# A change to a kernel

A Trainium2 kernel in raw Bass. Each change is traced through the code before it is run; then its result is given, and at the end why.

## The inputs

From the reference program:

~~~python
kernel_name = 'mk_perceiver_d1_seqx_r2_0f4abe'
~~~

The reference program's inputs, by name, type and shape:

~~~text
x: float32 [16, 64, 512]
ctx_1024: float32 [16, 512, 512]
L0_xattn_Wq: float32 [512, 512]
L0_xattn_bq: float32 [512]
L0_xattn_Wk: float32 [512, 512]
L0_xattn_bk: float32 [512]
L0_xattn_Wv: float32 [512, 512]
L0_xattn_bv: float32 [512]
L0_attn_x_proj_w: float32 [1024, 512]
L0_attn_dt_proj_w: float32 [1024, 512]
L0_attn_dt_proj_b: float32 [1024]
L0_attn_A_log: float32 [1024, 16]
L0_attn_D: float32 [1024]
L0_attn_B_proj_w: float32 [16, 512]
L0_attn_C_proj_w: float32 [16, 512]
L0_attn_conv_w: float32 [1024, 1, 4]
L0_attn_conv_b: float32 [1024]
L0_attn_out_proj_w: float32 [512, 1024]
L0_ffn_gate_weight: float32 [16, 512]
L0_ffn_e_bias: float32 [16]
L0_ffn_gate_proj: float32 [16, 256, 512]
L0_ffn_up_proj: float32 [16, 256, 512]
L0_ffn_down_proj: float32 [16, 512, 256]
~~~

## The kernel

This version passes the check below. Parts that the changes do not touch are left out, as marked.

~~~python
from contextlib import ExitStack
import concourse.bass as bass
from concourse import mybir
# ... lines 4 to 9 stand in the diff
DC = D // P
T = 64
NB = 16
S_CTX = 512
KEYS = S_CTX // 2
KC = KEYS // P
G = 4
GB = NB // G
# ... lines 18 to 27 stand in the diff
Q = H * TI
QB = Q // P
DI = 1024
NBK = DI // P
NS = 16
SW = NBK * GT
TAPS = 4
E = 16
TOPK = 4
# ... lines 37 to 42 stand in the diff
C_BV = C_BQ + DC
C_DTB = C_BV + DC
C_CW = C_DTB + NBK
C_CB = C_CW + NBK * TAPS
C_D = C_CB + NBK
C_A = C_D + NBK
C_BK = C_A + NBK * NS
C_EB = C_BK + DC * H
C_T4 = C_EB + E
# ... lines 52 to 131 stand in the diff
        sw_in = sem("small_w_in")
        wq_in = sem("wq_in")
        wk_in = sem("wk_in")
        wv_in = sem("wv_in")
        ctxT_in = [sem(f"ctx_t_in{s}") for s in range(2)]
        ctxN_in = [sem(f"ctx_n_in{s}") for s in range(2)]
# ... lines 138 to 144 stand in the diff
        act_step = sem("act_step")
        dve_step = sem("dve_step")
        aexp = sem("a_exp")
# ... lines 148 to 151 left out
        nrm_rdy = sem("norm_ready")
        a_full = sem("bankA_full")
        a_free = sem("bankA_free")
        d_full = sem("bankD_full")
        d_free = sem("bankD_free")
# ... lines 157 to 167 left out
        sp_rdy = sem("softplus_ready")
        tanh_rdy = sem("tanh_ready")
        dl_rdy = sem("delta_ready")
# ... lines 171 to 190 stand in the diff
            return NORM_A + n // NU * GROUP_A + DC + DC * DC + 2 * (n % NU + 1)
        block = es.enter_context(nc.Block())
        @block.sync
        def _(sp):
            def load_ctx_t(n):
                if n < G * NU:
                    if n >= 2:
                        sp.wait_ge(s_full, n - 1)
                    sp.dma_start(ctxT[n % 2], ctx_t[n // 2, n % 2].rearrange("(c p) k -> p c k", p=P))\
                      .then_inc(ctxT_in[n % 2], 16)
            def load_ctx_n(n):
                if n < G * NU:
# ... lines 203 to 205 left out
                    sp.dma_start(ctxN[n % 2], rows[n % 2]).then_inc(ctxN_in[n % 2], 16)
            def load_proj(g):
                sp.wait_ge(x1_rdy, g + 1)
                sp.dma_start(xp, xp_t.rearrange("(c p) n -> p c n", p=P)).then_inc(xpw_in, 16)
                sp.dma_start(dtw, dt_t.rearrange("(c p) n -> p c n", p=P)).then_inc(dtw_in, 16)
            def store_bc(g):
                sp.wait_ge(bc_rdy, g + 1)
                sp.dma_start(bc_dram[g], bcT).then_inc(bc_out, 16)
                sp.wait_ge(bc_out, 16 * (g + 1))
            def load_bc(k):
                if k >= 2:
# ... lines 217 to 236 stand in the diff
            sp.dma_start(wq, wq_t.rearrange("(c p) e -> p c e", p=P)).then_inc(wq_in, 16)
            sp.dma_start(wkt, wk.rearrange("(c p) e -> p c e", p=P)).then_inc(wk_in, 16)
            load_ctx_t(0)
            load_ctx_t(1)
            load_ctx_n(0)
            sp.dma_start(wv, wv_t.rearrange("(c p) e -> p c e", p=P)).then_inc(wv_in, 16)
            sp.dma_start(xs[:, NT:, :], x_v[:, NT:, :]).then_inc(xr_in, 16)
            sp.dma_start(bcw, bc_t.rearrange("(c p) e -> p c e", p=P)).then_inc(sw_in, 16)
            sp.dma_start(gwt, gate_t.rearrange("(c p) e -> p c e", p=P)).then_inc(sw_in, 16)
            sp.dma_start(ow, ow_t.rearrange("(k p) d -> p k d", p=P)).then_inc(ow_in, 16)
# ... lines 247 to 253 left out
            for g in range(G - 1):
                for s in range(LEAD):
                    load_bc(g * NS + s + 2)
                for k in range(NU):
# ... lines 258 to 260 left out
                    load_bc(g * NS + LEAD + k + 2)
                load_proj(g + 1)
                for s in range(LEAD + NU + 2, NS):
                    load_bc(g * NS + s)
# ... lines 265 to 280 stand in the diff
            ja, jd, norms = Count(), Count(), Count()
            def job_a():
                if ja.n >= 2:
                    pe.wait_ge(a_free, ja.n - 1)
                ja.n += 1
                return bank[6 + (ja.n - 1) % 2]
            def job_d():
                if jd.n >= 2:
                    pe.wait_ge(d_free, jd.n - 1)
                jd.n += 1
                return bank[4 + (jd.n - 1) % 2]
# ... lines 292 to 300 stand in the diff
                    mm.then_inc(a_full, 1)
            def attn_prep(g):
                if g == 0:
                    pe.wait_ge(wq_in, 16)
                pe.wait_ge(a_free, ja.n)
                for m in range(DC):
                    b = job_a()
                    for c in range(DC):
                        mm = pe.matmul(b[:, 0:GT], wq[:, c, m * P:(m + 1) * P], xT[:, c, :],
                                       start=(c == 0), stop=(c == DC - 1))
                    mm.then_inc(a_full, 1)
                pe.wait_ge(a_free, ja.n)
                b = job_d()
                for m in range(DC):
                    mm = pe.matmul(b[0:H, 0:GT], par[:, C_BK + m * H:C_BK + (m + 1) * H], qT[:, m, :],
# ... lines 316 to 366 left out
            def attention(g):
# ... lines 368 to 388 left out
                for t in range(NT):
                    b = job_d()
                    for m in range(DC):
                        mm = pe.transpose(b[:, m * P:(m + 1) * P], qT[:, m, t * P:(t + 1) * P], ident)
                    mm.then_inc(d_full, 1)
            def projections(g):
# ... lines 395 to 398 left out
                for c in range(DC):
                    mm = pe.matmul(b[0:2 * NS, 0:GT], bcw[:, c, :], xT[:, c, :], start=(c == 0), stop=(c == DC - 1))
                mm.then_inc(a_full, 1)
                for w, landed in ((xp, xpw_in), (dtw, dtw_in)):
                    pe.wait_ge(landed, 16 * (g + 1))
                    for k in range(0, NBK, 2):
                        b = job_a()
                        for kk in range(2):
                            for c in range(DC):
                                mm = pe.matmul(b[:, kk * GT:(kk + 1) * GT], w[:, c, (k + kk) * P:(k + kk + 1) * P],
                                               xT[:, c, :], start=(c == 0), stop=(c == DC - 1))
                        mm.then_inc(a_full, 1)
# ... lines 411 to 418 stand in the diff
                    for k in range(NBK):
# ... lines 420 to 466 stand in the diff
            attention(0)
            norm_transposes(0, NT, 2)
            projections(0)
            norm_transposes(NT, NT, 0)
            for g in range(G - 1):
                attention(g + 1)
                norm_transposes(0, NT, 2 if g + 2 < G else 1)
                projections(g + 1)
# ... lines 475 to 485 stand in the diff
            def step(ins):
                chain.n += 1
                ins.then_inc(act_step, 1)
                act.wait_ge(act_step, chain.n)
            def job_a():
                ja.n += 1
                act.wait_ge(a_full, ja.n)
                return bank[6 + (ja.n - 1) % 2]
            def norm_std(n):
                norms.n += 1
                act.wait_ge(var_rdy, norms.n)
# ... lines 497 to 503 stand in the diff
                for m in range(DC):
                    b = job_a()
                    o = qT[:, m, :].rearrange("p (b two i) -> p b i two", two=2, i=TI)
                    act.activation(o, b[:, 0:GT].rearrange("p (b i two) -> p b i two", two=2, i=TI), ACT.Identity,
                                   bias=par[:, C_BQ + m:C_BQ + m + 1], scale=DH ** -0.5).then_inc(a_free, 1)
# ... lines 509 to 580 left out
            def scan_decay(g, j, first=0, end=NBK):
                n = g * NS + j
                if j == 0 and first == 0:
                    act.wait_ge(dl_rdy, g + 1)
                if n >= 2 and first == 0:
                    act.wait_ge(scan_rd, n - 1)
                for k in range(first, end):
                    c = C_A + k * NS + j
                    ins = act.activation(dA[n % 2][:, k * GT:(k + 1) * GT], dlt[g % 2][:, k, :], ACT.Exp,
                                         scale=par[:, c:c + 1])
                if end == NBK:
                    ins.then_inc(da_rdy, 1)
            def attention_units(g):
                for k in range(NU):
                    n = g * NU + k
                    exps(n)
                    if g > 0:
                        scan_decay(g - 1, LEAD + k + 2, 0, NBK // 2)
                    normalise(n)
                    if k >= 1:
                        keep_ctx(k - 1)
                    if g > 0:
# ... lines 603 to 618 stand in the diff
                norm_copy(xT, NT)
                proj_bc(g)
                for k in range(0, NBK, 2):
# ... lines 622 to 641 left out
            for g in range(G - 1):
                scan_decay(g, 0)
                scan_decay(g, 1)
                attn_prep(g + 1)
                attention_units(g + 1)
                attn_end()
# ... lines 648 to 663 stand in the diff
            def step(ins):
                chain.n += 1
                ins.then_inc(dve_step, 1)
                dve.wait_ge(dve_step, chain.n)
            def job_d():
                jd.n += 1
                dve.wait_ge(d_full, jd.n)
                return bank[4 + (jd.n - 1) % 2]
            def norm(tile0, n, slot):
                tiles = [xs[:, tile0 + t, :] for t in range(n)]
                for t in range(n):
                    step(dve.bn_stats(st_[:, 6 * t:6 * t + 6], tiles[t]))
                for t in range(n):
                    ins = dve.bn_aggr(mv[:, t, :], st_[:, 6 * t:6 * t + 6])
                norms.n += 1
                ins.then_inc(var_rdy, 1)
                dve.wait_ge(std_rdy, norms.n)
                step(dve.reciprocal(rstd[:, 0:n], rstd[:, 0:n]))
                for t in range(n):
                    ins = dve.tensor_scalar(nrm[:, slot + t, :], tiles[t], mv[:, t, 0:1], rstd[:, t:t + 1],
                                            ALU.subtract, ALU.mult)
                ins.then_inc(nrm_rdy, 1)
                dve.wait_ge(nrm_rdy, norms.n)
# ... lines 687 to 699 left out
            def add_tiles(g):
                for t in range(NT):
                    b = job_d()
                    tile = xs[:, g * NT + t, :]
                    dve.tensor_tensor(tile, tile, b[:, :], ALU.add).then_inc(d_free, 1)
                dve.wait_ge(d_free, jd.n)
# ... lines 706 to 730 left out
            def y_start(g):
                for k in range(NBK):
                    ins = dve.tensor_scalar(acc[:, k, :], th_tmp[:, k * GT:(k + 1) * GT], par[:, C_D + k:C_D + k + 1],
                                            0.5, ALU.mult, ALU.mult)
                step(ins)
                first = dlt[g % 2].rearrange("p k (b t) -> p (k b) t", t=T)[:, :, 0:1]
                dve.memset(first, RESET).then_inc(dl_rdy, 1)
                dve.wait_ge(dl_rdy, g + 1)
            def invert_sums(n):
# ... lines 740 to 787 stand in the diff
                dve.tensor_tensor(m[2], x0, x1, ALU.add)
                step(dve.tensor_tensor(m[3], x2, x3, ALU.add))
# ... lines 790 to 835 stand in the diff
                ins = dve.memset(xi[s][:, :, 0:TAPS - 1], 0.0)
            ins.then_inc(pad_rdy, 1)
            dve.wait_ge(par_in, 16)
            step(dve.tensor_scalar(par[:, C_BQ:C_BQ + DC], par[:, C_BQ:C_BQ + DC], DH ** -0.5, None, ALU.mult))
# ... lines 840 to 856 left out
            for g in range(G - 1):
# ... lines 858 to 867 left out
                dve.nop().then_inc(x1_rdy, 1)
# ... lines 869 to 871 left out
                for k in range(0, NBK, 2):
                    if LEAD + NU + 1 + k // 2 < NS:
                        scan_step(g, LEAD + NU + 1 + k // 2)
                    conv(g + 1, k)
# ... lines 876 to 886 stand in the diff
    from concourse.bass_utils import run_bass_kernel_spmd
    a = {k: np.asarray(v) for k, v in inputs.items()}
    def cols(v, n):
# ... lines 890 to 894 left out
    tie = [np.broadcast_to(np.tril(np.ones((n, n), np.float32), -1).reshape(1, -1), (P, n * n)) for n in (NG, E)]
# ... lines 896 to 900 left out
    ctx = a["ctx_1024"]
# ... lines 902 to 915 left out
    for name, v in data.items():
        v = np.ascontiguousarray(v)
        arrays[f"in_{name}"] = v
        args.append(nc.dram_tensor(f"in_{name}", v.shape, F32, kind="ExternalInput").ap())
    args.append(nc.dram_tensor("bc_scratch", (G, 2 * NS, GT), F32, kind="Internal").ap())
    args.append(nc.dram_tensor("out_0", (G * GT, D), F32, kind="ExternalOutput").ap())
# ... lines 922 to 924 left out
~~~

## The check

Each version is built for the chip and then run in the instruction-level simulator with its race detector on. The run must end, and the outputs must be finite and agree with the reference within bounds. A version can fail by a data race, a semaphore race, a deadlock, NaN or inf, wrong values, a read of memory that it has not written, or a refusal by the build. The simulator fills memory that was never written with NaN and refuses most reads of bytes that still belong to an earlier tile.

## Change 1, to the kernel above

~~~diff
--- before.py
+++ after.py
@@ -4,6 +4,7 @@
 ALU = mybir.AluOpType
 ACT = mybir.ActivationFunctionType
 F32 = mybir.dt.float32
+F32R = mybir.dt.float32r
 AX_X = mybir.AxisListType.X
 P = 128
 D = 512
@@ -18,10 +19,6 @@
 GT = GB * T
 NT = GT // P
 NU = 2 * GB
-HALVES = 2
-HG = G // HALVES
-HT = HG * GT
-HNT = HT // P
 TI = T // 2
 H = 8
 DH = D // H
@@ -37,6 +34,13 @@
 I = 256
 IC = I // P
 NG = 4
+PIECES = 3
+CA = G - 1
+JA = E * CA
+JOBS = JA + E
+SCAN_JOBS = 40
+OUT_JOB = SCAN_JOBS + 2
+BK_PER_NORM = 512 // (NT * P)
 EPS = 1e-5
 RESET = 1e30
 C_BQ = 0
@@ -52,80 +56,107 @@
 C_T16 = C_T4 + NG * NG
 C_ID = C_T16 + E * E
 C_END = C_ID + P
+def job(j):
+    return (j // CA, j // CA, j % CA) if j < JA else (E + j - JA, j - JA, G - 1)
+def first_job(c):
+    return c if c < CA else JA
+def x_item(j):
+    return j + 2 * min(j + 1, CA) + (2 if j >= JA else 0)
+def y_item(j):
+    return j + (1 if j >= OUT_JOB else 0)
+def split_at(k):
+    f = CA * k if k < E else JA + k - E
+    if k == 0:
+        return (-1, -1, -1)
+    if k <= E:
+        return (max(f - 4, -1), f - 3, f - 2)
+    return (f - 2, f - 2, f - 1)
+SPLITS = {}
+for _k in range(2 * E):
+    for _p, _j in enumerate(split_at(_k)):
+        SPLITS.setdefault(_j, []).append((_k, _p))
+SCAN_PARTS = 4
+def scan_parts(j):
+    return [(q // SCAN_PARTS, q % SCAN_PARTS) for q in range(NS * SCAN_PARTS)
+            if q * SCAN_JOBS // (NS * SCAN_PARTS) == j]
 def perceiver_block(nc, x, ctx_t, ctx_n, wq_t, wk, wv_t, xp_t, dt_t, bc_t, ow_t, gate_t,
                     eg_t, eu_t, ed_t, params, bc_dram, out):
     with ExitStack() as es:
-        def sb(name, cols):
-            return es.enter_context(nc.sbuf_tensor(name, [P, cols], F32))
+        def sb(name, cols, dtype=F32, stack=es):
+            return stack.enter_context(nc.sbuf_tensor(name, [P, cols], dtype))
         def sem(name):
             return es.enter_context(nc.semaphore(name))
         xs_ = sb("x_tokens", G * NT * D)
         xs = xs_[:, :].rearrange("p (n d) -> p n d", d=D)
-        nrm_ = sb("normed", HNT * D)
+        nrm_ = sb("normed", 2 * NT * D)
         nrm = nrm_[:, :].rearrange("p (n d) -> p n d", d=D)
         sb8 = nrm_[0:H, 0:NU * Q].rearrange("p (u h i) -> p u h i", u=NU, h=H)
         bcT = nrm_[0:2 * NS, 0:GT]
-        lg, sc, sfc, gs = (nrm_[:, 1024 + k * HNT * E:1024 + (k + 1) * HNT * E] for k in range(4))
-        comb_ = sb("comb", HNT * E)
+        comb_ = sb("comb", G * NT * E)
         xT_ = sb("normed_t", DC * GT)
         xT = xT_[:, :].rearrange("p (c t) -> p c t", c=DC)
-        qT_ = sb("q_t", DC * GT)
-        qT = qT_[:, :].rearrange("p (m t) -> p m t", m=DC)
-        QT_ = sb("queries_ctx", NU * DC * Q)
-        QT = QT_[:, :].rearrange("p (u c q) -> p u c q", u=NU, c=DC)
-        dtw = QT_[:, 0:4096].rearrange("p (c n) -> p c n", c=DC)
-        xp = QT_[:, 4096:8192].rearrange("p (c n) -> p c n", c=DC)
-        sp_tmp = QT_[:, 0:SW]
-        th_tmp = QT_[:, SW:2 * SW]
-        MW = 2 * DC * I + IC * D
-        eg = [QT_[:, s * MW:s * MW + 1024].rearrange("p (c i) -> p c i", c=DC) for s in range(2)]
-        eu = [QT_[:, s * MW + 1024:s * MW + 2048].rearrange("p (c i) -> p c i", c=DC) for s in range(2)]
-        ed = [QT_[:, s * MW + 2048:s * MW + 3072].rearrange("p (c d) -> p c d", c=IC) for s in range(2)]
-        ctx_ = sb("ctx", 2 * (DC * KEYS + KC * D))
-        ctxT = [ctx_[:, s * 2048:s * 2048 + 1024].rearrange("p (c k) -> p c k", c=DC) for s in range(2)]
-        ctxN = [ctx_[:, s * 2048 + 1024:s * 2048 + 2048].rearrange("p (j d) -> p j d", j=KC) for s in range(2)]
         ow_ = sb("out_w", NBK * D)
         ow = ow_[:, :].rearrange("p (k d) -> p k d", k=NBK)
-        pp_ = sb("probs", 4 * QB * KEYS)
-        prob = [pp_[:, s * 512:(s + 1) * 512].rearrange("p (b k) -> p b k", b=QB) for s in range(2)]
-        probT = [pp_[:, 1024 + s * 512:1536 + s * 512].rearrange("p (j q) -> p j q", j=KC) for s in range(2)]
-        rk1 = pp_[:, 0:1024]
-        rk2 = pp_[:, 1024:2048]
-        w_ = sb("attn_weights", 3 * DC * D)
-        wq, wkt, wv = (w_[:, k * 2048:(k + 1) * 2048].rearrange("p (c d) -> p c d", c=DC) for k in range(3))
-        xTm = w_[:, 0:2048].rearrange("p (c t) -> p c t", c=DC)
-        th = [w_[:, 2048 + s * 512:2560 + s * 512] for s in range(2)]
-        hc = [w_[:, 3072 + s * 1024:4096 + s * 1024].rearrange("p (i t) -> p i t", i=IC) for s in range(2)]
         dA_ = sb("decay", 2 * SW)
         dA = [dA_[:, s * SW:(s + 1) * SW] for s in range(2)]
         hs_ = sb("state", SW)
         acc_ = sb("y_acc", SW)
-        del_ = sb("delta", 2 * SW)
-        u_ = sb("u", 2 * SW)
         acc = acc_[:, :].rearrange("p (k t) -> p k t", k=NBK)
-        del_s = [del_[:, s * SW:(s + 1) * SW] for s in range(2)]
-        u_s = [u_[:, s * SW:(s + 1) * SW] for s in range(2)]
-        dlt, u = ([a.rearrange("p (k t) -> p k t", k=NBK) for a in v] for v in (del_s, u_s))
+        del_1 = sb("delta_odd", SW)
+        u_1 = sb("u_odd", SW)
         bcs_ = sb("bc_bcast", 4 * GT)
         bcs = [bcs_[:, s * 2 * GT:(s + 1) * 2 * GT].rearrange("p (w t) -> p w t", w=2) for s in range(2)]
-        XP = GB * (T + TAPS - 1)
-        xi_ = sb("conv_in", 2 * 2 * XP)
-        xi = [xi_[:, s * 2 * XP:(s + 1) * 2 * XP].rearrange("p (k t) -> p k t", t=T + TAPS - 1) for s in range(2)]
         par = sb("params", C_END)
-        bcw_ = sb("bc_weights", DC * 2 * NS)
-        bcw = bcw_[:, :].rearrange("p (c n) -> p c n", c=DC)
         gwt_ = sb("gate_weights", DC * E)
         gwt = gwt_[:, :].rearrange("p (c n) -> p c n", c=DC)
         ident = par[:, C_ID:C_ID + P]
-        st_ = sb("stats", 6 * HNT)
-        mv_ = sb("mean_var", 2 * HNT)
+        st_ = sb("stats", 6 * NT)
+        mv_ = sb("mean_var", 2 * NT)
         mv = mv_[:, :].rearrange("p (n k) -> p n k", k=2)
-        rstd = sb("rstd", HNT)
+        rstd = sb("rstd", NT)
         nmax = sb("neg_max", 2 * QB)
         rsum = sb("row_sum", 2 * QB)
         ones8 = sb("ones", 1)
         epsc = sb("eps", 1)
+        with ExitStack() as early:
+            ctx_ = sb("ctx", 2 * (DC * KEYS + KC * D), stack=early)
+            ctxT = [ctx_[:, s * 2048:s * 2048 + 1024].rearrange("p (c k) -> p c k", c=DC) for s in range(2)]
+            ctxN = [ctx_[:, s * 2048 + 1024:s * 2048 + 2048].rearrange("p (j d) -> p j d", j=KC) for s in range(2)]
+            w_ = sb("attn_weights", 3 * DC * D, stack=early)
+            wq, wkt, wv = (w_[:, k * 2048:(k + 1) * 2048].rearrange("p (c d) -> p c d", c=DC) for k in range(3))
+            pp_ = sb("probs", 4 * QB * KEYS, stack=early)
+            prob = [pp_[:, s * 512:(s + 1) * 512].rearrange("p (b k) -> p b k", b=QB) for s in range(2)]
+            probT = [pp_[:, 1024 + s * 512:1536 + s * 512].rearrange("p (j q) -> p j q", j=KC) for s in range(2)]
+            qT_ = sb("q_t", DC * GT, stack=early)
+            qT = qT_[:, :].rearrange("p (m t) -> p m t", m=DC)
+            del_0 = sb("delta_even", SW, stack=early)
+            u_0 = sb("u_even", SW, stack=early)
+            XP = GB * (T + TAPS - 1)
+            xi_ = sb("conv_in", 2 * 2 * XP, stack=early)
+            xi = [xi_[:, s * 2 * XP:(s + 1) * 2 * XP].rearrange("p (k t) -> p k t", t=T + TAPS - 1) for s in range(2)]
+            bcw_ = sb("bc_weights", DC * 2 * NS, stack=early)
+            bcw = bcw_[:, :].rearrange("p (c n) -> p c n", c=DC)
+            QT_ = sb("queries_ctx", NU * DC * Q, stack=early)
+            QT = QT_[:, :].rearrange("p (u c q) -> p u c q", u=NU, c=DC)
+            dtw = QT_[:, 0:4096].rearrange("p (c n) -> p c n", c=DC)
+            xp = QT_[:, 4096:8192].rearrange("p (c n) -> p c n", c=DC)
+            sp_tmp = QT_[:, 0:SW]
+            th_tmp = QT_[:, SW:2 * SW]
+        del_s = [del_0[:, :], del_1[:, :]]
+        u_s = [u_0[:, :], u_1[:, :]]
+        dlt, u = ([a.rearrange("p (k t) -> p k t", k=NBK) for a in v] for v in (del_s, u_s))
+        raw = [sb(f"raw_w{p}", 1024)[:, :] for p in range(PIECES)]
+        w_hi, w_lo = ([[sb(f"w_{n}{p}_{s}", 1024, F32R)[:, :].rearrange("p (c i) -> p c i", c=IC if p == 2 else DC)
+                        for s in range(2)] for p in range(PIECES)] for n in ("hi", "lo"))
+        xm_hi, xm_lo = ([sb(f"x_{n}_{s}", DC * GT, F32R)[:, :] for s in range(CA)] for n in ("hi", "lo"))
+        h_hi, h_lo = ([sb(f"hidden_{n}_{s}", IC * GT, F32R)[:, :] for s in range(2)] for n in ("hi", "lo"))
+        th = [sb(f"tanh_{s}", IC * GT)[:, :] for s in range(2)]
+        hid = [sb(f"hidden_{s}", IC * GT)[:, :] for s in range(2)]
+        lg, sc, sfc, gs = (sb(f"route_{n}", NT * E)[:, :] for n in ("rank", "score", "choice", "group"))
+        ranks = [nrm_[:, s * NT * D:(s + 1) * NT * D] for s in range(2)]
         bank = [es.enter_context(nc.psum_tensor(f"bank{i}", [P, 512], F32)) for i in range(8)]
+        X = [(bank[0], bank[1]), (bank[2], bank[3])]
+        Y = [(bank[4], bank[5]), (bank[6], bank[7])]
         par_in = sem("params_in")
         x_in = sem("x_in")
         xr_in = sem("x_rest_in")
@@ -138,7 +169,7 @@
         dtw_in = sem("dt_w_in")
         xpw_in = sem("xp_w_in")
         ow_in = sem("out_w_in")
-        ew_in = [sem(f"expert_w_in{s}") for s in range(2)]
+        raw_in = [sem(f"raw_w_in{p}") for p in range(PIECES)]
         bc_in = [sem(f"bc_in{s}") for s in range(2)]
         bc_out = sem("bc_written")
         out_done = sem("out_done")
@@ -171,20 +202,26 @@
         da_rdy = sem("decay_ready")
         scan_rd = sem("decay_read")
         step_done = sem("scan_step_done")
-        gu_full = sem("gate_up_full")
+        w_hi_rdy = [sem(f"w_hi_ready{p}") for p in range(PIECES)]
+        w_rdy = [sem(f"w_split{p}") for p in range(PIECES)]
+        xt_rdy = sem("experts_x_t_ready")
+        xm_rdy = sem("experts_x_split")
+        lg_rdy = sem("logits_ready")
+        x_full = sem("x_pair_full")
+        x_free = sem("x_pair_free")
         th_rdy = sem("tanh_gate_ready")
-        h_rdy = sem("hidden_ready")
-        y_full = sem("y_full")
-        y_free = sem("y_free")
+        o_rdy = sem("hidden_ready")
+        h_hi_rdy = sem("hidden_hi_ready")
+        h_rdy = sem("hidden_split")
+        y_full = sem("y_pair_full")
+        y_free = sem("y_pair_free")
         out_rdy = sem("out_ready")
         LEAD = 5
-        NORM_A = DC * NT // HNT
+        NORM_A = DC // BK_PER_NORM
         ATTN_A = DC + DC * DC + 2 * NU + DC
         PROJ_A = 1 + NBK
         GROUP_A = 2 * NORM_A + ATTN_A + PROJ_A
         CONV_JOBS = [NORM_A + ATTN_A + NORM_A + 1 + g * GROUP_A for g in range(G)]
-        last = CONV_JOBS[G - 1] + NBK
-        ROUTE_JOBS = [last + (DC + 1) * (h + 1) for h in range(HALVES)]
         class Count:
             n = 0
         def ctx_read(n):
@@ -217,20 +254,19 @@
                     sp.wait_ge(step_done, k - 1)
                 src = bc_dram[k // NS].rearrange("(w s) t -> s w t", w=2)[k % NS]
                 sp.dma_start(bcs[k % 2], src.unsqueeze(0).to_broadcast([P, 2, GT])).then_inc(bc_in[k % 2], 16)
-            def load_expert(k):
-                if k < HALVES * E:
-                    e = k % E
-                    if k < 2:
+            def load_raw(k, p):
+                if k < 2 * E:
+                    if k == 0:
                         sp.wait_ge(dl_rdy, G)
                     else:
-                        sp.wait_ge(y_full, HNT * (k - 1))
-                    sp.dma_start(eg[k % 2], eg_t[e].rearrange("(c p) i -> p c i", p=P)).then_inc(ew_in[k % 2], 16)
-                    sp.dma_start(eu[k % 2], eu_t[e].rearrange("(c p) i -> p c i", p=P)).then_inc(ew_in[k % 2], 16)
-                    sp.dma_start(ed[k % 2], ed_t[e].rearrange("(c p) d -> p c d", p=P)).then_inc(ew_in[k % 2], 16)
-            def store_out(h):
-                sp.wait_ge(out_rdy, h + 1)
-                sp.dma_start(out[h * HT:(h + 1) * HT].rearrange("(n p) d -> p n d", p=P),
-                             xs[:, h * HNT:(h + 1) * HNT, :]).then_inc(out_done, 16)
+                        sp.wait_ge(w_rdy[p], k)
+                    w = (eg_t, eu_t, ed_t)[p][k % E]
+                    sp.dma_start(raw[p].rearrange("p (c i) -> p c i", c=IC if p == 2 else DC),
+                                 w.rearrange("(c p) i -> p c i", p=P)).then_inc(raw_in[p], 16)
+            def store_out(first, end, ready):
+                sp.wait_ge(out_rdy, ready)
+                sp.dma_start(out[first * P:end * P].rearrange("(n p) d -> p n d", p=P), xs[:, first:end, :])\
+                  .then_inc(out_done, 16)
             sp.dma_start(par[:, :], params).then_inc(par_in, 16)
             x_v = x.rearrange("(n p) d -> p n d", p=P)
             sp.dma_start(xs[:, 0:NT, :], x_v[:, 0:NT, :]).then_inc(x_in, 16)
@@ -265,16 +301,16 @@
                 store_bc(g + 1)
                 load_bc((g + 1) * NS)
                 load_bc((g + 1) * NS + 1)
-            load_expert(0)
-            load_expert(1)
-            for e in range(E):
-                load_expert(e + 2)
-                if e + 2 < NS:
-                    load_bc((G - 1) * NS + e + 2)
-            store_out(0)
-            for e in range(E):
-                load_expert(E + e + 2)
-            store_out(1)
+            for p in range(PIECES):
+                load_raw(0, p)
+            for j in range(-1, JOBS):
+                for k, p in SPLITS.get(j, []):
+                    load_raw(k + 1, p)
+                for state, part in scan_parts(j):
+                    if part == SCAN_PARTS - 1 and state + 2 < NS:
+                        load_bc((G - 1) * NS + state + 2)
+            store_out(0, CA * NT, 1)
+            store_out(CA * NT, G * NT, 2)
             sp.wait_ge(out_done, 32)
         @block.tensor
         def _(pe):
@@ -292,9 +328,9 @@
             def norm_transposes(first, n, new):
                 norms.n += new
                 pe.wait_ge(nrm_rdy, norms.n)
-                for c0 in range(0, DC, HNT // n):
+                for c0 in range(0, DC, BK_PER_NORM):
                     b = job_a()
-                    for c in range(HNT // n):
+                    for c in range(BK_PER_NORM):
                         for t in range(n):
                             mm = pe.transpose(b[:, (c * n + t) * P:(c * n + t + 1) * P],
                                               nrm[:, first + t, (c0 + c) * P:(c0 + c + 1) * P], ident)
@@ -411,8 +447,6 @@
             def out_proj(g):
                 if g == 0:
                     pe.wait_ge(ow_in, 16)
-                if g == G - 1:
-                    pe.wait_ge(y_free, HNT * E)
                 pe.wait_ge(step_done, NS * (g + 1))
                 for t in range(NT):
                     b = job_d()
@@ -420,47 +454,66 @@
                         mm = pe.matmul(b[:, :], acc[:, k, t * P:(t + 1) * P], ow[:, k, :],
                                        start=(k == 0), stop=(k == NBK - 1))
                     mm.then_inc(d_full, 1)
-            def route():
-                norm_transposes(0, HNT, 1)
-                pe.wait_ge(a_free, ja.n)
-                b = job_a()
-                for t in range(HNT):
-                    for c in range(DC):
-                        mm = pe.matmul(b[:, t * E:(t + 1) * E], xTm[:, c, t * P:(t + 1) * P], gwt[:, c, :],
-                                       start=(c == 0), stop=(c == DC - 1))
-                mm.then_inc(a_full, 1)
-            def gate_up(n):
-                k, i = n // IC, n % IC
-                if i == 0:
-                    pe.wait_ge(ew_in[k % 2], 48 * (k // 2 + 1))
+            def x_pair(n):
                 if n >= 2:
-                    pe.wait_ge(h_rdy, n - 1)
-                for w, o in ((eg, 0), (eu, 1)):
-                    for c in range(DC):
-                        mm = pe.matmul(bank[2 * (n % 2) + o][:, :], w[k % 2][:, c, i * P:(i + 1) * P], xTm[:, c, :],
-                                       start=(c == 0), stop=(c == DC - 1))
-                mm.then_inc(gu_full, 1)
-            def down(k):
-                pe.wait_ge(h_rdy, IC * (k + 1))
-                if k % E > 0:
-                    pe.wait_ge(y_free, HNT * k)
-                else:
-                    pe.wait_ge(d_free, jd.n)
-                    pe.wait_ge(a_free, ja.n)
-                for t in range(HNT):
+                    pe.wait_ge(x_free, n - 1)
+                return X[n % 2]
+            def prepare(c):
+                n = x_item(first_job(c)) - 2
+                b = x_pair(n)
+                norms.n += 1
+                pe.wait_ge(nrm_rdy, norms.n)
+                for k in range(DC):
+                    for t in range(NT):
+                        o = (k % BK_PER_NORM * NT + t) * P
+                        mm = pe.transpose(b[k // BK_PER_NORM][:, o:o + P], nrm[:, c % 2 * NT + t, k * P:(k + 1) * P], ident)
+                mm.then_inc(x_full, 1)
+                b = x_pair(n + 1)
+                pe.wait_ge(xt_rdy, c + 1)
+                for t in range(NT):
+                    for k in range(DC):
+                        mm = pe.matmul(b[0][:, t * E:(t + 1) * E], xT[:, k, t * P:(t + 1) * P], gwt[:, k, :],
+                                       start=(k == 0), stop=(k == DC - 1))
+                mm.then_inc(x_full, 1)
+            def split_matmul(o, w, x, chunks):
+                terms = [(a, b, k) for a, b in ((0, 0), (0, 1), (1, 0)) for k in range(chunks)]
+                for q, (a, b, k) in enumerate(terms):
+                    mm = pe.matmul(o, w[a](k), x[b](k), start=(q == 0), stop=(q == len(terms) - 1))
+                return mm
+            def gate_up(j):
+                k, e, c = job(j)
+                b = x_pair(x_item(j))
+                if first_job(c) == j:
+                    pe.wait_ge(xm_rdy, c + 1)
+                xm = [(lambda q, v=v: v[c % CA][:, q * GT:(q + 1) * GT]) for v in (xm_hi, xm_lo)]
+                for p in range(2):
+                    pe.wait_ge(w_rdy[p], k + 1)
                     for i in range(IC):
-                        mm = pe.matmul(bank[4 + t][:, :], hc[k % 2][:, i, t * P:(t + 1) * P], ed[k % 2][:, i, :],
-                                       start=(i == 0), stop=(i == IC - 1))
-                    mm.then_inc(y_full, 1)
-            def experts(h):
-                gate_up(h * E * IC)
-                gate_up(h * E * IC + 1)
-                for k in range(h * E, (h + 1) * E):
-                    if (k + 1) % E:
-                        gate_up(IC * (k + 1))
-                    down(k)
-                    if (k + 1) % E:
-                        gate_up(IC * (k + 1) + 1)
+                        w = [(lambda q, v=v: v[p][k % 2][:, q, i * P:(i + 1) * P]) for v in (w_hi, w_lo)]
+                        mm = split_matmul(b[p][:, i * GT:(i + 1) * GT], w, xm, DC)
+                mm.then_inc(x_full, 1)
+            def y_pair(n):
+                if n >= 2:
+                    pe.wait_ge(y_free, n - 1)
+                return Y[n % 2]
+            def down(j):
+                k, e, c = job(j)
+                b = y_pair(y_item(j))
+                pe.wait_ge(w_rdy[2], k + 1)
+                pe.wait_ge(h_rdy, j + 1)
+                for t in range(NT):
+                    hp = [(lambda q, v=v: v[j % 2][:, q * GT + t * P:q * GT + (t + 1) * P]) for v in (h_hi, h_lo)]
+                    w = [(lambda q, v=v: v[2][k % 2][:, q, :]) for v in (w_hi, w_lo)]
+                    mm = split_matmul(b[t][:, :], hp, w, IC)
+                mm.then_inc(y_full, 1)
+            def last_out_proj():
+                b = y_pair(y_item(OUT_JOB) - 1)
+                pe.wait_ge(step_done, NS * G)
+                for t in range(NT):
+                    for k in range(NBK):
+                        mm = pe.matmul(b[t][:, :], acc[:, k, t * P:(t + 1) * P], ow[:, k, :],
+                                       start=(k == 0), stop=(k == NBK - 1))
+                mm.then_inc(y_full, 1)
             pe.wait_ge(par_in, 16)
             pe.wait_ge(ones_rdy, 1)
             norm_transposes(0, NT, 1)
@@ -475,11 +528,17 @@
                 if g + 2 < G:
                     norm_transposes(NT, NT, 0)
                 out_proj(g)
-            route()
-            experts(0)
-            out_proj(G - 1)
-            route()
-            experts(1)
+            pe.wait_ge(d_free, jd.n)
+            pe.wait_ge(a_free, ja.n)
+            for j in range(-2, JOBS):
+                if j + 2 < JOBS:
+                    if first_job(job(j + 2)[2]) == j + 2:
+                        prepare(job(j + 2)[2])
+                    gate_up(j + 2)
+                if j == OUT_JOB:
+                    last_out_proj()
+                if j >= 0:
+                    down(j)
         @block.scalar
         def _(act):
             ja, chain, norms = Count(), Count(), Count()
@@ -497,7 +556,7 @@
                 act.activation(rstd[:, 0:n], mv[:, 0:n, 1], ACT.Sqrt, bias=epsc[:, 0:1]).then_inc(std_rdy, 1)
             def norm_copy(dst, n):
                 flat = dst.rearrange("p c t -> p (c t)")
-                for c in range(DC * n // HNT):
+                for c in range(DC // BK_PER_NORM):
                     b = job_a()
                     act.activation(flat[:, c * 512:(c + 1) * 512], b[:, :], ACT.Copy).then_inc(a_free, 1)
             def attn_prep(g):
@@ -603,16 +662,37 @@
                         scan_decay(g - 1, LEAD + k + 2, NBK // 2)
                     copy_probs(n)
                 keep_ctx(NU - 1)
-            def gate_tanh(n):
-                act.wait_ge(gu_full, n + 1)
-                if n >= 2:
-                    act.wait_ge(h_rdy, n - 1)
-                act.activation(th[n % 2], bank[2 * (n % 2)][:, :], ACT.Tanh, scale=0.5).then_inc(th_rdy, 1)
-            def route():
-                norm_std(HNT)
-                norm_copy(xTm, HNT)
-                b = job_a()
-                act.activation(lg, b[:, 0:HNT * E], ACT.Exp, scale=-1.0).then_inc(a_free, 1)
+            def split_hi(k, p):
+                act.wait_ge(raw_in[p], 16 * (k + 1))
+                if k >= 2:
+                    last = CA * (k - 1) - 1 if k - 2 < E else JA + k - 2 - E
+                    if p < 2:
+                        act.wait_ge(x_full, x_item(last) + 1)
+                    else:
+                        act.wait_ge(y_full, y_item(last) + 1)
+                act.activation(w_hi[p][k % 2].rearrange("p c i -> p (c i)"), raw[p], ACT.Copy).then_inc(w_hi_rdy[p], 1)
+            def prepare(c):
+                n = x_item(first_job(c)) - 2
+                act.wait_ge(x_full, n + 1)
+                for k in range(2):
+                    ins = act.activation(xT_[:, k * 512:(k + 1) * 512], X[n % 2][k][:, :], ACT.Copy)
+                    ins = act.activation(xm_hi[c % CA][:, k * 512:(k + 1) * 512], X[n % 2][k][:, :], ACT.Copy)
+                ins.then_inc(xt_rdy, 1)
+                if c + 1 < CA:
+                    norm_std(NT)
+                act.wait_ge(x_full, n + 2)
+                act.activation(lg, X[(n + 1) % 2][0][:, 0:NT * E], ACT.Exp, scale=-1.0).then_inc(lg_rdy, 1)
+            def gate_tanh(j):
+                n = x_item(j)
+                act.wait_ge(x_full, n + 1)
+                if j >= 2:
+                    act.wait_ge(o_rdy, j - 1)
+                act.activation(th[j % 2], X[n % 2][0][:, :], ACT.Tanh, scale=0.5).then_inc(th_rdy, 1)
+            def hidden_hi(j):
+                act.wait_ge(o_rdy, j + 1)
+                if j >= 2:
+                    act.wait_ge(y_full, y_item(j - 2) + 1)
+                act.activation(h_hi[j % 2], hid[j % 2], ACT.Copy).then_inc(h_hi_rdy, 1)
             def projections(g):
                 late = list(range(LEAD + NU + 2, NS)) if g > 0 else []
                 norm_std(NT)
@@ -648,16 +728,28 @@
                 if g + 2 < G:
                     norm_std(NT)
                 projections(g + 1)
-            route()
             scan_decay(G - 1, 0)
             scan_decay(G - 1, 1)
-            for n in range(E * IC):
-                gate_tanh(n)
-                if n % IC == 1 and n // IC + 2 < NS:
-                    scan_decay(G - 1, n // IC + 2)
-            route()
-            for n in range(E * IC, 2 * E * IC):
-                gate_tanh(n)
+            act.wait_ge(dl_rdy, G)
+            norm_std(NT)
+            for j in range(-1, JOBS):
+                if j + 1 < JOBS and first_job(job(j + 1)[2]) == j + 1:
+                    prepare(job(j + 1)[2])
+                early = [kp for kp in SPLITS.get(j, []) if kp[1] < 2 or kp[0] <= E]
+                for k, p in early:
+                    split_hi(k, p)
+                if j + 1 < JOBS:
+                    gate_tanh(j + 1)
+                if j == OUT_JOB + 1:
+                    norm_std(NT)
+                if j >= 0:
+                    hidden_hi(j)
+                for k, p in SPLITS.get(j, []):
+                    if (k, p) not in early:
+                        split_hi(k, p)
+                for state, part in scan_parts(j):
+                    if part == 1 and state + 2 < NS:
+                        scan_decay(G - 1, state + 2)
         @block.vector
         def _(dve):
             jd, chain, norms = Count(), Count(), Count()
@@ -740,48 +832,64 @@
                 dve.wait_ge(p_exp, n + 1)
                 rs = rsum[:, n % 2 * QB:(n % 2 + 1) * QB]
                 dve.reciprocal(rs, rs).then_inc(sum_rdy, 1)
-            def scan_step(g, j, unit=None):
+            def scan_step(g, j, unit=None, parts=range(SCAN_PARTS)):
                 n = g * NS + j
                 h = hs_[:, :]
                 h3 = h.rearrange("p (k t) -> p k t", k=NBK)
                 bs, cs = (bcs[n % 2][:, w, :].unsqueeze(1).to_broadcast([P, NBK, GT]) for w in range(2))
-                dve.wait_ge(bc_in[n % 2], 16 * (n // 2 + 1))
-                step(dve.tensor_tensor(h3, u[g % 2], bs, ALU.mult))
+                if 0 in parts:
+                    dve.wait_ge(bc_in[n % 2], 16 * (n // 2 + 1))
+                    step(dve.tensor_tensor(h3, u[g % 2], bs, ALU.mult))
                 if unit is not None:
                     invert_sums(unit)
-                dve.wait_ge(da_rdy, n + 1)
-                dve.tensor_tensor_scan(h, dA[n % 2], h, 0.0, ALU.mult, ALU.add).then_inc(scan_rd, 1)
-                dve.wait_ge(scan_rd, n + 1)
-                step(dve.tensor_tensor(h3, h3, cs, ALU.mult))
-                dve.tensor_tensor(acc_[:, :], acc_[:, :], h, ALU.add).then_inc(step_done, 1)
-                dve.wait_ge(step_done, n + 1)
-            def rank(out, v, n, tie):
-                gt = rk1[:, 0:HNT * n * n].rearrange("p (t i j) -> p t i j", t=HNT, i=n)
-                eq = rk2[:, 0:HNT * n * n].rearrange("p (t i j) -> p t i j", t=HNT, i=n)
-                for t in range(HNT):
+                if 1 in parts:
+                    dve.wait_ge(da_rdy, n + 1)
+                    dve.tensor_tensor_scan(h, dA[n % 2], h, 0.0, ALU.mult, ALU.add).then_inc(scan_rd, 1)
+                    dve.wait_ge(scan_rd, n + 1)
+                if 2 in parts:
+                    step(dve.tensor_tensor(h3, h3, cs, ALU.mult))
+                if 3 in parts:
+                    dve.tensor_tensor(acc_[:, :], acc_[:, :], h, ALU.add).then_inc(step_done, 1)
+                    dve.wait_ge(step_done, n + 1)
+            def rank(out, v, n, tie, scratch):
+                rk1, rk2 = scratch[:, 0:NT * E * E], scratch[:, NT * E * E:]
+                gt = rk1[:, 0:NT * n * n].rearrange("p (t i j) -> p t i j", t=NT, i=n)
+                eq = rk2[:, 0:NT * n * n].rearrange("p (t i j) -> p t i j", t=NT, i=n)
+                for t in range(NT):
                     mine = v[:, t, :].unsqueeze(2).to_broadcast([P, n, n])
                     other = v[:, t, :].unsqueeze(1).to_broadcast([P, n, n])
                     dve.tensor_tensor(gt[:, t], other, mine, ALU.is_gt)
                     ins = dve.tensor_tensor(eq[:, t], other, mine, ALU.is_equal)
                 step(ins)
-                ties = tie.unsqueeze(1).to_broadcast([P, HNT, n * n])
-                flat = [r[:, 0:HNT * n * n].rearrange("p (t q) -> p t q", t=HNT) for r in (rk1, rk2)]
+                ties = tie.unsqueeze(1).to_broadcast([P, NT, n * n])
+                flat = [r[:, 0:NT * n * n].rearrange("p (t q) -> p t q", t=NT) for r in (rk1, rk2)]
                 step(dve.tensor_tensor(flat[1], flat[1], ties, ALU.mult))
                 step(dve.tensor_tensor(flat[0], flat[0], flat[1], ALU.add))
-                step(dve.tensor_reduce(out, rk1[:, 0:HNT * n * n].rearrange("p (r j) -> p r j", j=n), AX_X, ALU.add))
-            def route(h):
-                if h == 0:
+                step(dve.tensor_reduce(out, rk1[:, 0:NT * n * n].rearrange("p (r j) -> p r j", j=n), AX_X, ALU.add))
+            def prepare_norm(c):
+                if c == 0:
                     dve.wait_ge(bc_out, 16 * G)
-                norm(h * HNT, HNT, 0)
-                dve.wait_ge(a_free, ROUTE_JOBS[h])
+                norm(c * NT, NT, c % 2 * NT)
+            def prepare_input(c):
+                n = x_item(first_job(c)) - 2
+                dve.wait_ge(xt_rdy, c + 1)
+                for k in range(2):
+                    v = slice(k * 512, (k + 1) * 512)
+                    ins = dve.tensor_tensor(xm_lo[c % CA][:, v], X[n % 2][k][:, :], xm_hi[c % CA][:, v], ALU.subtract)
+                ins.then_inc(x_free, 1)
+                dve.wait_ge(x_free, n + 1)
+                dve.nop().then_inc(xm_rdy, 1)
+            def route(c):
+                dve.wait_ge(lg_rdy, c + 1)
+                dve.nop().then_inc(x_free, 1)
                 tie4, tie16 = par[:, C_T4:C_T4 + NG * NG], par[:, C_T16:C_T16 + E * E]
-                eb = par[:, C_EB:C_EB + E].unsqueeze(1).to_broadcast([P, HNT, E])
+                eb = par[:, C_EB:C_EB + E].unsqueeze(1).to_broadcast([P, NT, E])
                 step(dve.tensor_scalar(sc, lg, 1.0, None, ALU.add))
                 step(dve.reciprocal(sc, sc))
-                tiles = lambda v: v.rearrange("p (t e) -> p t e", t=HNT)
+                tiles = lambda v: v.rearrange("p (t e) -> p t e", t=NT)
                 step(dve.tensor_tensor(tiles(sfc), tiles(sc), eb, ALU.add))
                 f = sfc.rearrange("p (r k) -> p r k", k=E // NG)
-                m = [gs[:, k * HNT * NG:(k + 1) * HNT * NG] for k in range(4)]
+                m = [gs[:, k * NT * NG:(k + 1) * NT * NG] for k in range(4)]
                 x0, x1, x2, x3 = (f[:, :, k] for k in range(4))
                 dve.tensor_tensor(m[0], x0, x1, ALU.max)
                 dve.tensor_tensor(m[1], x2, x3, ALU.max)
@@ -790,46 +898,54 @@
                 step(dve.tensor_tensor(m[0], m[0], m[1], ALU.add))
                 step(dve.tensor_tensor(m[2], m[2], m[3], ALU.max))
                 step(dve.tensor_tensor(m[0], m[0], m[2], ALU.max))
-                rank(m[1], tiles(m[0]), NG, tie4)
+                rank(m[1], tiles(m[0]), NG, tie4, ranks[c % 2])
                 step(dve.tensor_scalar(m[1], m[1], 2.0, None, ALU.is_lt))
-                step(dve.tensor_tensor(f, f, m[1].unsqueeze(2).to_broadcast([P, HNT * NG, E // NG]), ALU.mult))
-                rank(lg, tiles(sfc), E, tie16)
+                step(dve.tensor_tensor(f, f, m[1].unsqueeze(2).to_broadcast([P, NT * NG, E // NG]), ALU.mult))
+                rank(lg, tiles(sfc), E, tie16, ranks[c % 2])
                 step(dve.tensor_scalar(lg, lg, float(TOPK), None, ALU.is_lt))
                 step(dve.tensor_tensor(sc, sc, lg, ALU.mult))
-                den = gs[:, 0:HNT]
+                den = gs[:, 0:NT]
                 step(dve.tensor_reduce(den, tiles(sc), AX_X, ALU.add))
                 step(dve.tensor_scalar(den, den, 1e-20, None, ALU.add))
                 step(dve.reciprocal(den, den))
                 step(dve.tensor_scalar(den, den, 0.5, None, ALU.mult))
-                step(dve.tensor_tensor(tiles(comb_[:, :]), tiles(sc), den.unsqueeze(2).to_broadcast([P, HNT, E]), ALU.mult))
-            def hidden(n):
-                k, i = n // IC, n % IC
-                dve.wait_ge(th_rdy, n + 1)
-                if i == 0 and k >= 2:
-                    dve.wait_ge(y_full, HNT * (k - 1))
-                o = hc[k % 2][:, i, :]
-                step(dve.scalar_tensor_tensor(out=o, in0=th[n % 2], scalar=1.0, in1=bank[2 * (n % 2)][:, :],
-                                              op0=ALU.add, op1=ALU.mult))
-                dve.tensor_tensor(o, o, bank[2 * (n % 2) + 1][:, :], ALU.mult).then_inc(h_rdy, 1)
-            def add_expert(k):
-                for t in range(HNT):
-                    tile = xs[:, (k // E) * HNT + t, :]
-                    dve.wait_ge(y_full, HNT * k + t + 1)
-                    dve.scalar_tensor_tensor(out=tile, in0=bank[4 + t][:, :], scalar=comb_[:, t * E + k % E:t * E + k % E + 1],
-                                             in1=tile, op0=ALU.mult, op1=ALU.add).then_inc(y_free, 1)
-                dve.wait_ge(y_free, HNT * (k + 1))
-            def experts(h):
-                hidden(h * E * IC)
-                hidden(h * E * IC + 1)
-                for k in range(h * E, (h + 1) * E):
-                    if h == 0:
-                        scan_step(G - 1, k)
-                    if (k + 1) % E:
-                        hidden(IC * (k + 1))
-                    add_expert(k)
-                    if (k + 1) % E:
-                        hidden(IC * (k + 1) + 1)
-                dve.nop().then_inc(out_rdy, 1)
+                step(dve.tensor_tensor(tiles(comb_[:, c * NT * E:(c + 1) * NT * E]), tiles(sc), den.unsqueeze(2).to_broadcast([P, NT, E]), ALU.mult))
+            def split_lo(k, p):
+                dve.wait_ge(w_hi_rdy[p], k + 1)
+                flat = [v[p][k % 2].rearrange("p c i -> p (c i)") for v in (w_hi, w_lo)]
+                dve.tensor_tensor(flat[1], raw[p], flat[0], ALU.subtract).then_inc(w_rdy[p], 1)
+            def hidden(j):
+                b = X[x_item(j) % 2]
+                dve.wait_ge(th_rdy, j + 1)
+                o = hid[j % 2]
+                if j >= 2:
+                    dve.wait_ge(h_rdy, j - 1)
+                step(dve.scalar_tensor_tensor(out=o, in0=th[j % 2], scalar=1.0, in1=b[0][:, :], op0=ALU.add, op1=ALU.mult))
+                dve.tensor_tensor(o, o, b[1][:, :], ALU.mult).then_inc(x_free, 1)
+                dve.wait_ge(x_free, x_item(j) + 1)
+                dve.nop().then_inc(o_rdy, 1)
+            def hidden_lo(j):
+                dve.wait_ge(h_hi_rdy, j + 1)
+                dve.tensor_tensor(h_lo[j % 2], hid[j % 2], h_hi[j % 2], ALU.subtract).then_inc(h_rdy, 1)
+            def add_expert(j):
+                k, e, c = job(j)
+                n = y_item(j)
+                dve.wait_ge(y_full, n + 1)
+                for t in range(NT):
+                    tile = xs[:, c * NT + t, :]
+                    w = (c * NT + t) * E + e
+                    ins = dve.scalar_tensor_tensor(out=tile, in0=Y[n % 2][t][:, :], scalar=comb_[:, w:w + 1],
+                                                   in1=tile, op0=ALU.mult, op1=ALU.add)
+                ins.then_inc(y_free, 1)
+                dve.wait_ge(y_free, n + 1)
+            def add_last_scan():
+                n = y_item(OUT_JOB) - 1
+                dve.wait_ge(y_full, n + 1)
+                for t in range(NT):
+                    tile = xs[:, CA * NT + t, :]
+                    ins = dve.tensor_tensor(tile, tile, Y[n % 2][t][:, :], ALU.add)
+                ins.then_inc(y_free, 1)
+                dve.wait_ge(y_free, n + 1)
             dve.memset(epsc[:, :], EPS)
             dve.memset(ones8[:, :], 1.0).then_inc(ones_rdy, 1)
             for s in range(2):
@@ -876,11 +992,38 @@
                 scan_inputs(g + 1)
                 add_tiles(g)
                 y_start(g + 1)
-            route(0)
-            experts(0)
-            add_tiles(G - 1)
-            route(1)
-            experts(1)
+            prepare_norm(0)
+            for j in range(-1, JOBS):
+                if j + 1 < JOBS and first_job(job(j + 1)[2]) == j + 1:
+                    c = job(j + 1)[2]
+                    prepare_input(c)
+                    if c + 1 < CA:
+                        prepare_norm(c + 1)
+                    route(c)
+                early = [kp for kp in SPLITS.get(j, []) if kp[1] < 2 or kp[0] <= E]
+                for k, p in early:
+                    split_lo(k, p)
+                if j + 1 < JOBS:
+                    hidden(j + 1)
+                parts = scan_parts(j)
+                for state, part in parts[:1]:
+                    scan_step(G - 1, state, parts=(part,))
+                if j - 1 == OUT_JOB:
+                    add_last_scan()
+                    prepare_norm(G - 1)
+                if j >= 1:
+                    add_expert(j - 1)
+                if j - 1 == JA - 1:
+                    dve.nop().then_inc(out_rdy, 1)
+                if j >= 0:
+                    hidden_lo(j)
+                for k, p in SPLITS.get(j, []):
+                    if (k, p) not in early:
+                        split_lo(k, p)
+                for state, part in parts[1:]:
+                    scan_step(G - 1, state, parts=(part,))
+            add_expert(JOBS - 1)
+            dve.nop().then_inc(out_rdy, 1)
 def kernel(**inputs):
     import numpy as np
     import concourse.bacc as bacc
~~~

### Trace

1. The hunks, in order.
- F32R is added. The HALVES names go; PIECES=3, CA=3, JA=48, JOBS=64, OUT_JOB=42 and BK_PER_NORM=2 come.
- The index helpers and the SPLITS and scan_parts tables are new.
- SBUF: an `early` stack is closed, then raw, w_hi/lo, xm_hi/lo, h_hi/lo, th, hid and route buffers follow. PSUM pairs are X (banks 0-3) and Y (banks 4-7).
- Semaphores: ew_in and gu_full go; raw_in, w_hi_rdy, w_rdy, xt_rdy, xm_rdy, lg_rdy, x_full/x_free, o_rdy and h_hi_rdy come.
- SP: load_raw and store_out ranges. PE: prepare, split_matmul, gate_up, down, last_out_proj. ACT: split_hi, prepare, gate_tanh, hidden_hi. DVE: scan_step in parts, rank scratch, route, split_lo, hidden, hidden_lo, adds.

2. Space. Permanent columns: xs 4096, nrm 2048, comb 128, xT 1024, ow 4096, dA 4096, hs and acc 4096, delta_odd and u_odd 4096, bcs 1024, par 640, gwt 64, small 28: 25436. Early: 4096+6144+2048+1024+2048+2048+1072+128+8192 = 26800. The peak is 52236*4 = 208944 B, against the roughly 208 KiB (212992 B) the Trainium skill's SBUF page leaves. Late: 3072+12288+6144+2048+1024+1024+128 = 25728, below 26800. It fits, with about 3,800 B over.

3. Do late buffers overwrite live early data? Group 3 uses index 1, so its scan reads delta_odd and u_odd, which are permanent. delta_even and u_even served group 2, whose scans precede y_start(3). That function ends in the increment taking dl_rdy to 4 after reading th_tmp. SP has `sp.wait_ge(dl_rdy, G)`, ACT has `act.wait_ge(dl_rdy, G)`, and DVE is past it in its own order. PE reads of bcw, xp, dtw, qT and ctx ended before their consumers finished. Closed by dl_rdy.

4. Item numbering. x_item(0)=2, with prepare items 0 and 1; x_item(1)=5 with 3, 4; x_item(2)=8 with 6, 7; x_item(47)=53; x_item(48)=56 with 54, 55; x_item(63)=71. There are no gaps. DVE frees in that order: prepare_input, the route nop, hidden. PE waits x_free n-1, hence item n-2 freed. The route nop frees a bank only ACT reads, after `dve.wait_ge(lg_rdy, c + 1)`. Other nops follow a wait on the preceding DVE completion, so the nop warning on the PSUM page is met.

5. Can the start deadlock? PE prepare(0) fills item 0, then waits xt_rdy 1. ACT copies xT and xm_hi and then enters norm_std, needing var_rdy. DVE does prepare_input(0), then prepare_norm(1), which supplies it. ACT then takes x_full 2 and gives lg; DVE routes, splits and reaches hidden(0). SP's first splits wait w_rdy[0]>=1, [1]>=1, [2]>=1, [0]>=2, matching ACT/DVE order (0,0),(0,1),(0,2),(1,0). PE item 4 waits x_free 3, from hidden(0), already reachable, and xt_rdy 2 from the next ACT trip. No cycle.

6. Middle trip: k=2 has f=6 and splits at (2,3,4). Slot 0 was last used by job 2: p<2 waits x_full 9, p=2 waits y_full 3. gate_up(2) is issued at PE trip 0 and down(2) at trip 2, both before ACT needs them. gate_up(6) is at trip 4, after splits at 2 and 3. raw[p] is reloaded only after w_rdy[p] reaches k, which follows both readers. One DMA at a time uses each raw_in, so counts of 16 are unambiguous.

7. The late change: k=17 splits p0 and p1 at 47 and p2 at 48. last=47, so x_full 54 (gate_up(47), PE trip 45) and y_full 49 (down(47), trip 47). The p2 split is not early and comes after hidden_hi(48) and hidden_lo(48). PE trip 46 runs prepare(3) before down(46) and waits xt_rdy 4 from ACT trip 47. Does ACT trip 46 need down(46)? Of PE it waits y_full 46 (job 44) and gate_up(47) only. DVE trip 46 adds job 45. DVE trip 47 adds job 46 after hidden(48), when down(46) is reachable. The chain ends.

8. Y pairs. y_item(41)=41, the output projection takes 42 and job 42 takes 43. last_out_proj waits y_free 41 and step_done 64. The 64 scan parts map to trips 0-39, one or two each, in order, so 64 is reached. DVE trip 43 adds item 42, normalises group 3, then adds job 42. ACT norm_std at trip 43 follows gate_tanh(44), as hidden(44) precedes prepare_norm(3).

9. Scan parts. scan_decay(3, s+2) follows part 1 of s and waits scan_rd 48+s+1; SP's load_bc for s+2 waits step_done 48+s+1, part 3 of s. Part 0 of s+2 comes later. hs_ is touched by nothing between parts. Clean.

10. Buffer reuse. th[j%2] waits o_rdy j-1, meaning hidden(j-2) is done. hid waits h_rdy j-1, after both readers. h_hi waits y_full of job j-2; h_lo follows through h_hi_rdy. w_lo inherits ACT's wait through w_hi_rdy. xT is rewritten after the later transposes, hence after earlier logits, since the TensorE page has matmuls complete in program order. lg for c+1 is written after item n+1, whose x_pair wait needs a hidden past route(c). xm slot 0 for c=3 is written after item 54, beyond job 45.

11. ranks[c%2] lies in nrm. route(c) writes it after xt_rdy, so its transposes are finished; prepare_norm(c+1) uses the other half. rk1 and rk2 are 512 columns each, enough for NT*E*E=512. bcT is guarded by bc_out 64.

12. PSUM use. ACT and DVE alternate on an X pair via xt_rdy and th_rdy. gate_up makes two groups in one bank one after another; the second start clears bits of a finished group, which is harmless. Before item 0, PE waits d_free and a_free. Bank sizes 512 match.

13. Values. hi is an F32R copy and lo is the subtraction; hi*hi+hi*lo+lo*hi drops only lo*lo. Both matmul operands are F32R, written as F32R by ACT and DVE. Routing logits and out projection stay F32. The hidden layout q*GT+t*P matches i*GT. comb is indexed (c*NT+t)*E+e for write and read. Outputs: group 0-2 rows after job 47, the rest after job 63, each behind y_free waits; out_done 32 is met. The Trainium skill does not state an F32R operand rule beyond this that the shapes break.

14. The riskiest access is a late buffer over early memory, closed by dl_rdy reaching G; next is the prepare(3) hand-over, closed by step 7. Remaining doubt lies in builder rules for F32R and handles sliced after the early stack closes. No fault was found, so a pass is forecast.

Verdict before the run: it passes the check (chance of passing: 77 in 100).

### Result

The version passed the check.

## Why change 1 passed

A near version failed with a data race:

~~~text
RaceCondition: Single-core race (core 0)
READ(normed) without proper synchronization with prior op WRITE(normed) which is DVE instruction #587, but this READ is only synchronized with DVE instructions through #576.
Prior Instruction I-10089 : DVE TensorTensor wait:S[dve_step]>=227 out=[dt.float32@normed_set:[[2048, 128], [1, 16]]] in=[dt.float32@route_group_set:[[32, 128], [0, 4], [1, 4]], dt.float32@route_group_set:[[32, 128], [1, 4], [0, 4]]] op=AluOpType.is_gt 
[cut]
~~~

From that version to this one:

~~~diff
--- before.py
+++ after.py
@@ -154,5 +154,5 @@
         hid = [sb(f"hidden_{s}", IC * GT)[:, :] for s in range(2)]
         lg, sc, sfc, gs = (sb(f"route_{n}", NT * E)[:, :] for n in ("rank", "score", "choice", "group"))
-        rk1, rk2 = (nrm_[:, k * 512:(k + 1) * 512] for k in range(2))
+        ranks = [nrm_[:, s * NT * D:(s + 1) * NT * D] for s in range(2)]
         bank = [es.enter_context(nc.psum_tensor(f"bank{i}", [P, 512], F32)) for i in range(8)]
         X = [(bank[0], bank[1]), (bank[2], bank[3])]
@@ -852,5 +852,6 @@
                     dve.tensor_tensor(acc_[:, :], acc_[:, :], h, ALU.add).then_inc(step_done, 1)
                     dve.wait_ge(step_done, n + 1)
-            def rank(out, v, n, tie):
+            def rank(out, v, n, tie, scratch):
+                rk1, rk2 = scratch[:, 0:NT * E * E], scratch[:, NT * E * E:]
                 gt = rk1[:, 0:NT * n * n].rearrange("p (t i j) -> p t i j", t=NT, i=n)
                 eq = rk2[:, 0:NT * n * n].rearrange("p (t i j) -> p t i j", t=NT, i=n)
@@ -898,8 +899,8 @@
                 step(dve.tensor_tensor(m[2], m[2], m[3], ALU.max))
                 step(dve.tensor_tensor(m[0], m[0], m[2], ALU.max))
-                rank(m[1], tiles(m[0]), NG, tie4)
+                rank(m[1], tiles(m[0]), NG, tie4, ranks[c % 2])
                 step(dve.tensor_scalar(m[1], m[1], 2.0, None, ALU.is_lt))
                 step(dve.tensor_tensor(f, f, m[1].unsqueeze(2).to_broadcast([P, NT * NG, E // NG]), ALU.mult))
-                rank(lg, tiles(sfc), E, tie16)
+                rank(lg, tiles(sfc), E, tie16, ranks[c % 2])
                 step(dve.tensor_scalar(lg, lg, float(TOPK), None, ALU.is_lt))
                 step(dve.tensor_tensor(sc, sc, lg, ALU.mult))
@@ -918,4 +919,6 @@
                 dve.wait_ge(th_rdy, j + 1)
                 o = hid[j % 2]
+                if j >= 2:
+                    dve.wait_ge(h_rdy, j - 1)
                 step(dve.scalar_tensor_tensor(out=o, in0=th[j % 2], scalar=1.0, in1=b[0][:, :], op0=ALU.add, op1=ALU.mult))
                 dve.tensor_tensor(o, o, b[1][:, :], ALU.mult).then_inc(x_free, 1)
~~~

The riskiest place is `normed`, which holds two normalised groups and also the routing scratch. On DVE, `prepare_norm(c + 1)` runs before `route(c)`. For c = 1 it writes group 2 into slot 0, columns 0 to 1023, raises `nrm_rdy`, and only then does `route(1)` write its ranks. PE's `prepare(2)` transposes wait on `nrm_rdy` and, through `x_pair(6)`, on `x_free` 5, which the nop at the start of `route(1)` raises. Neither wait covers the ranks that DVE writes afterwards.

The near version kept `rk1, rk2` fixed in columns 0 to 1023. Those are safe for c = 0, whose successor goes to slot 1, but not for c = 1. The message fits: the write is an `is_gt` with 16 elements per partition, the size of one token tile of the NG rank, at DVE #587, and the read is synchronized only through #576. In `route`, ten DVE instructions stand between that nop and the first `is_gt`, which agrees with #576 and #587. The reader is cut from the message, but in the printed code the only reads of this half that lack a later wait on DVE are PE's transposes of group 2.

`ranks[c % 2]` moves the scratch to the half of group c itself. That half is dead: `prepare_input` waits `xt_rdy` c + 1, which ACT raises after `x_full` n + 1, after group c's transposes. For c = 2 no next norm precedes `route`, and `prepare_norm(3)` comes at trip 43. The diff also adds a `h_rdy` wait in `hidden`; it guards `hid`, not `normed`, and has no part in this fault.

The deciding rule comes from the code and the message: a wait covers only writes before its increment. Without the change, overwritten group 2 data on a chip is likely, not run.

The trace in hindsight. The forecast was right. Step 11 decided it: scratch in `ranks[c%2]` after `xt_rdy`, next norm in "the other half". It did not spell out that `prepare_norm(c + 1)` comes before `route(c)`, which is why the half matters; step 5 gives that order only for c = 0. Recounted: 52236 columns, 208944 B, about 3,800 B spare; x items 2, 5, 8, 53, 56, 71; y items 41, 42, 43. Step 3 rests partly on left-out lines for the last readers of the early buffers. The pass settles the doubts of step 14 for the build: F32R operands and handles used after the early stack closes are accepted.

To carry over. When scratch shares a buffer with double-buffered data and the next item is produced before the current one is finished, check for an odd and an even index that the scratch lies in the current item's own slot and after its last reader.
